# A change to a kernel

A Trainium2 kernel in raw Bass. Each change is traced through the code before it is run; then its result is given, and at the end why.

## The inputs

From the reference program:

~~~python
kernel_name = 'mk_xattn_ffn_d2_seqx_r8_7a8386'
~~~

The reference program's inputs, by name, type and shape:

~~~text
x: float32 [8, 128, 128]
ctx_768: float32 [8, 128, 96]
L0_xattn_Wq: float32 [128, 512]
L0_xattn_Wk: float32 [96, 512]
L0_xattn_Wv: float32 [96, 512]
L0_xattn_Wo: float32 [512, 128]
L0_xattn_bo: float32 [128]
L0_ffn_Wg: float32 [128, 8]
L0_ffn_W1: float32 [8, 128, 256]
L0_ffn_W2: float32 [8, 128, 256]
L0_ffn_W3: float32 [8, 256, 128]
L1_xattn_Wq: float32 [128, 128]
L1_xattn_bq: float32 [128]
L1_xattn_Wk: float32 [96, 128]
L1_xattn_bk: float32 [128]
L1_xattn_Wv: float32 [96, 128]
L1_xattn_bv: float32 [128]
L1_xattn_Wo: float32 [128, 128]
L1_xattn_bo: float32 [128]
L1_ffn_k0: bool [256, 512]
L1_ffn_k1: bool [512, 512]
L1_ffn_k2: bool [512, 128]
L1_ffn_s0: float32 []
L1_ffn_s1: float32 []
L1_ffn_s2: float32 []
~~~

## The kernel

This version passes the check below. Parts that the changes do not touch are left out, as marked.

~~~python
from contextlib import ExitStack
import concourse.bass as bass
from concourse import mybir
F32 = mybir.dt.float32
F32R = mybir.dt.float32r
I32 = mybir.dt.int32
U32 = mybir.dt.uint32
U8 = mybir.dt.uint8
ALU = mybir.AluOpType
ACT = mybir.ActivationFunctionType
X = mybir.AxisListType.X
P = 128
NB = 8
NP = NB // 2
TG = 512
NT = NB * P // TG
C = 128
CK = 96
CK1 = CK + 1
H0, D0 = 8, 64
I0 = H0 * D0
NC0 = I0 // P
E = 8
HID = 256
NH = HID // P
H1, D1 = 16, 8
NG = 4
NS = 4
VW = 32
F1, F2 = 512, 512
EPS = 1e-5
RSQRT_SEED = 0x5F3759DF
def f32(ap):
    return ap.bitcast(F32)
def program(nc, a, out):
    with ExitStack() as ctx:
        def sb(name, shape, dt=F32):
            return ctx.enter_context(nc.sbuf_tensor(name, shape, dt))
        def sem(name):
            return ctx.enter_context(nc.semaphore(name))
# ... lines 41 to 47 left out
        ctxT_hi = sb("ctxT_hi", [CK1, NB * P], F32R)
        ctxT_lo = sb("ctxT_lo", [CK1, NB * P], F32R)
# ... lines 50 to 84 left out
        top = sb("top", [P, NB, 8])
# ... lines 86 to 90 left out
        gs = sb("gs", [P, NB])
# ... lines 92 to 100 left out
        wk1 = sb("wk1", [CK1, C])
        wk1_hi, wk1_lo = wk0_hi, wk0_lo
# ... lines 103 to 110 left out
        row_i = sb("row_i", [P, 1], I32)
        bit_i = sb("bit_i", [P, 3], I32)
        is_lo = sb("is_lo", [P, 3])
        sign = sb("sign", [P, 3])
        part = sb("part", [P, 2, TG], F32R)
        k_st = sb("k_st", [P, NG, NB * P], F32R)
        h_a = sb("h_a", [P, 2, NG, TG], F32R)
# ... lines 118 to 128 left out
        scale = sb("scale", [P, 3])
        scale2 = sb("scale2", [P, 3])
        h_c = sb("h_c", [P, 2, F1 // P, TG], F32R)
        uT = kT0[:, 0:2, :].rearrange("p t (c n) -> p t c n", c=NH)
        silu = kT0[:, 2, :].rearrange("p (c n) -> p c n", c=NH)
        relu = kT0[:, :, :].rearrange("p t (c n) -> p (t c) n", c=2)
        lgT = kT0[0:E, 3, :]
        v1 = v0[:, :, 0:C]
        v_a = qo[:, :, :, :].rearrange("p z a (b h d) -> p (z a b) h d", h=H1, d=VW)
        q_all = h_c[:, :, :, :].rearrange("p s k n -> p (s k n)").rearrange("p (g n) -> p g n", g=NG)
        top_w = probs[:, :, :, :].rearrange("p s h k -> p s (h k)")[:, :, 0:TG].rearrange("p s (g m) -> p s g m", g=NG)
        q_sh = h_a[:, 0, 0:2, :]
        p1T = probsT[:, :, :, :].rearrange("p a (r g) q -> p a r g q", r=2)
        h_b = k_st[:, :, :].rearrange("p (s g) (u n) -> p s (g u) n", s=2, u=2)
        D_ORDER = ([(0, 0, m) for m in range(4)] + [(1, 0, 0), (1, 0, 1), (1, 0, 2), (0, 1, 0), (0, 1, 1), (0, 1, 2),
                    (0, 1, 3), (1, 0, 3)] + [(1, 1, m) for m in range(4)] + [(2, 0, 0), (2, 1, 0)])
# ... lines 145 to 147 left out
        ps = ctx.enter_context(nc.psum_tensor("ps", [P, 8, 512], F32))
        D_POOL = (0, 2, 8)
        D_BANK = (1, 0, 2, 3, 4, 5)
        ND = len(D_BANK)
        def lo_count(n):
            return sum((m in D_POOL) == (n in D_POOL) for m in range(n + 1))
        M0 = 6
        NK1 = 2 * NP
        LN_BANK = ((M0, 5), (4, M0 + 1), (3, M0 + 1), (0, M0 + 1))
        S_BANK, E_BANK, W_BANK = 0, 2, 4
        def q_bank(n):
            return n if n < NG else 5 + 2 * (n % 2)
        def t_bank(b):
            return 5 if b < NB - 1 else M0
        def o_cols(b):
            return (W_BANK, 0) if b < NB - 1 else (M0, P)
# ... lines 164 to 167 left out
        const_ok, zeros_ok, split_w0, split_w1, masks = (sem(n) for n in (
            "const_ok", "zeros_ok", "split_w0", "split_w1", "masks"))
# ... lines 170 to 172 left out
        ln_st, ln_mv, ln_nw, ln_seed, ln_rs, ln_nm, ln_xn, ln_ps, ln_hi, ln_lo = (sem(n) for n in (
            "ln_st", "ln_mv", "ln_nw", "ln_seed", "ln_rs", "ln_nm", "ln_xn", "ln_ps", "ln_hi", "ln_lo"))
        xb0, xb1 = sem("xb0"), sem("xb1")
        a_q_ps, a_qe, a_qo, a_s, a_max, a_exp, a_pt_ps, a_pt_v, a_pt_a, a_o, a_rs, a_norm, a_oT, a_wo, a_x = (
            sem("a_" + n) for n in ("q_ps", "qe", "qo", "s", "max", "exp", "pt_ps", "pt_v", "pt_a", "o", "rs", "norm",
                                    "oT", "wo", "x"))
        g_T, g_lT, g_ps, g_lg, g_top, g_idx, g_f, g_d, g_e, g_s, g_w, g_pick, g_sel, g_ok = (
            sem("g_" + n) for n in ("T", "lT", "ps", "lg", "top", "idx", "f", "d", "e", "s", "w", "pick", "sel", "ok"))
        b_hi, b_lo, b_h, b_g, b_silu, b_u, b_y, b_acc = (
            sem("b_" + n) for n in ("hi", "lo", "h", "g", "silu", "u", "y", "acc"))
        k1_ps, k1_part, k1_st, v1_ps, v1_ok = (sem(n) for n in ("k1_ps", "k1_part", "k1_st", "v1_ps", "v1_ok"))
        c_q_ps, c_part, c_q, c_v, c_s, c_max, c_w, c_qa, c_st, c_exp, c_o, c_ov, c_ovT, c_rs, c_norm, \
            c_oT_ps, c_oT, c_wo, c_x = (
                sem("c_" + n) for n in ("q_ps", "part", "q", "v", "s", "max", "w", "qa", "st", "exp", "o",
                                        "ov", "ovT", "rs", "norm", "oT_ps", "oT", "wo", "x"))
        d_w, d_ps, d_relu_a, d_relu_v, d_yT, d_hi, d_lo, d_lo_p, d_y, d_yT_ps, d_x = (
            sem("d_" + n) for n in ("w", "ps", "relu_a", "relu_v", "yT", "hi", "lo", "lo_p", "y", "yT_ps", "x"))
        A = a
        def stacked(ap):
            return ap[:, :].rearrange("c (h p d) -> c h p d", p=NS, d=D1)
        def repeated(ap):
            return ap[:, :].rearrange("c (h d) -> c h d", d=D1).unsqueeze(2).to_broadcast([ap.shape[0], H1, NS, D1])
        def row(ap, n):
            return ap.rearrange("(o c) -> o c", o=1).to_broadcast([n, ap.shape[0]])
        block = ctx.enter_context(nc.Block())
        @block.sync
        def _(sp):
            sp.dma_start(ctx_sb[:, :, :], A["ctx_768"].rearrange("b t c -> t b c")).then_inc(ld_ctx, 16)
            sp.dma_start(wv0[:, :], A["L0_xattn_Wv"]).then_inc(ld_v0, 16)
            sp.dma_start(x_sb[:, :, :], A["x"].rearrange("b t c -> t b c")).then_inc(ld_x, 16)
            for dst, src in ((wk0, A["L0_xattn_Wk"]), (wq0, A["L0_xattn_Wq"]),
                             (wo0[:, :, :], A["L0_xattn_Wo"].rearrange("(k p) c -> p k c", p=P)),
# ... lines 205 to 211 left out
            for dst, src in ((k0_i[:, :, :], A["L1_ffn_k0"].rearrange("(k p) c -> p k c", p=P)),
# ... lines 213 to 215 left out
                             (scale[:, 2:3], row(A["L1_ffn_s2"], P))):
                sp.dma_start(dst, src).then_inc(ld_d, 16)
            def load_up(e, buf):
                sp.dma_start(w12[:, buf, 0:HID], A["L0_ffn_W1"][bass.ds(e, 1)].rearrange("o p h -> p (o h)")).then_inc(ld_up[buf], 16)
                sp.dma_start(w12[:, buf, HID:2 * HID], A["L0_ffn_W2"][bass.ds(e, 1)].rearrange("o p h -> p (o h)")).then_inc(ld_up[buf], 16)
            def load_down(e, buf):
                sp.dma_start(w3[:, buf, :, :], A["L0_ffn_W3"][bass.ds(e, 1)].rearrange("o (k p) c -> p (o k) c", p=P)).then_inc(ld_down[buf], 16)
            sp.wait_ge(split_w0, 2)
            for buf in range(2):
                load_up(buf, buf)
                load_down(buf, buf)
            with sp.Fori(1, E // 2) as i:
                for buf in range(2):
                    sp.wait_ge(b_lo, i * 2 + (buf - 1))
                    load_up(i * 2 + buf, buf)
                    sp.wait_ge(b_y, i * 4 + (2 * buf - 2))
                    load_down(i * 2 + buf, buf)
            for t in range(NT):
                sp.wait_ge(d_x, t + 1)
                sp.dma_start(out[t * 4:t * 4 + 4].rearrange("b t c -> t b c"),
                             fin[:, t, :].rearrange("p (b c) -> p b c", c=C)).then_inc(stored, 16)
            sp.wait_ge(stored, 16 * NT)
        @block.gpsimd
        def _(pool):
            step = [0]
            def chain(ins):
                step[0] += 1
                ins.then_inc(pool_step, 1)
                pool.wait_ge(pool_step, step[0])
            def ln_root(s, t):
                pool.wait_ge(ln_seed, s)
                bs = slice(4 * t, 4 * t + 4)
                v, y, h, z = ve[:, bs], rs[:, bs], nt[:, bs], nu[:, bs]
                chain(pool.tensor_tensor(h, y, y, ALU.mult))
                chain(pool.tensor_tensor(h, h, v, ALU.mult))
                chain(pool.tensor_scalar(z, h, -10.0 / 3, None, ALU.add))
                chain(pool.tensor_tensor(z, z, h, ALU.mult))
                chain(pool.tensor_scalar(z, z, 5.0, None, ALU.add))
                chain(pool.tensor_tensor(y, z, y, ALU.mult))
                chain(pool.tensor_tensor(h, y, y, ALU.mult))
                chain(pool.tensor_tensor(h, h, v, ALU.mult))
                chain(pool.tensor_scalar(h, h, -0.5 * 0.375 ** 3, 1.5 * 0.375, ALU.mult, ALU.add))
                pool.tensor_tensor(y, h, y, ALU.mult).then_inc(ln_rs, 1)
            def ln_scale(s, t):
                pool.wait_ge(ln_rs, s)
                for b in range(4 * t, 4 * t + 4):
                    pool.tensor_scalar(xn[:, b, :], x_sb[:, b, :], meanvar[:, b, 0:1], rs[:, b:b + 1],
                                       ALU.subtract, ALU.mult).then_inc(ln_xn, 1)
# ... lines 264 to 275 left out
            for w, hi, lo in ((wk0, wk0_hi, wk0_lo), (wq0, wq0_hi, wq0_lo)):
                rows = w.shape[0]
                chain(pool.tensor_copy(hi[0:rows, :], w))
                pool.tensor_tensor(lo[0:rows, :], w, f32(hi[0:rows, :]), ALU.subtract).then_inc(split_w0, 1)
            pool.wait_ge(ld_x, 16)
            for b in range(NB):
                pool.wait_ge(ln_xn, b + 1)
                pool.tensor_tensor(x_sb[:, b, :], x_sb[:, b, :], bo0[:, :], ALU.add).then_inc(xb0, 1)
            pool.wait_ge(ld_w1, 16 * 8)
            def split_repeated(w, hi, lo):
                chain(pool.tensor_copy(stacked(hi), repeated(w)))
                chain(pool.tensor_tensor(stacked(lo), repeated(w), stacked(f32(hi)), ALU.subtract))
                chain(pool.memset(stacked(f32(hi))[:, :, NS - 1, :], 0.0))
                pool.memset(stacked(f32(lo))[:, :, NS - 1, :], 0.0).then_inc(split_w1, 1)
            pool.wait_ge(k0_ps, NC0 * NT)
            split_repeated(wk1, wk1_hi, wk1_lo)
            pool.wait_ge(split_w1, 1)
            chain(pool.memset(stacked(f32(wk1_hi))[CK:CK1, :, NS - 1, 0:1], 1.0))
            pool.memset(f32(ones_r[:, :]), 1.0).then_inc(split_w1, 1)
            pool.memset(f32(bq1_s[:, :]), 0.0).then_inc(split_w1, 1)
            def split_expert(e, buf):
                pool.wait_ge(ld_up[buf], (e - buf) * 16 + 32)
                if not isinstance(e, int) or e >= 2:
                    pool.wait_ge(b_g, e * 4 - 4)
                pool.tensor_tensor(w12_hi[:, buf, :], w12[:, buf, :], zero[:, :].to_broadcast([P, 2 * HID]),
                                   ALU.add).then_inc(b_hi, 1)
                pool.wait_ge(b_hi, e + 1)
                pool.tensor_tensor(w12_lo[:, buf, :], w12[:, buf, :], f32(w12_hi[:, buf, :]), ALU.subtract).then_inc(b_lo, 1)
            split_expert(0, 0)
            split_expert(1, 1)
            pool.wait_ge(ld_d, 16 * 6)
            pool.tensor_scalar(d1_w[:, :, :], k1_u[:, :, :], 2.0, -1.0, ALU.mult, ALU.add).then_inc(d_w, 1)
            pool.tensor_scalar(d2_w[:, :, :], k2_u[:, :, :], 2.0, -1.0, ALU.mult, ALU.add).then_inc(d_w, 1)
            pool.wait_ge(a_q_ps, 2 * NP)
            split_repeated(wq1, wq1_hi, wq1_lo)
            ln_root(1, 0)
            pool.wait_ge(a_wo, NB)
            with pool.Fori(1, E // 2) as i:
                for buf in range(2):
                    split_expert(i * 2 + buf, buf)
            pool.memset(top_w, 0.0).then_inc(zeros_ok, 1)
            chain(pool.memset(qo[:, :, :, :], 0.0))
            chain(pool.memset(v_a[:, :, :, D1:D1 + 1], 1.0))
            pool.wait_ge(v1_ok, NT)
            pool.tensor_copy(v_a[:, :, :, 0:D1], v1.rearrange("p b (h d) -> p b h d", d=D1)).then_inc(c_v, 1)
            for b in range(NB):
                if b == 4:
# ... lines 323 to 337 left out
        def _(pe):
            def keep_clock(n, bank):
                for _ in range(2 * n):
                    pe.matmul(ps[:, bank, 0:P], ones[:, 0:1].to_broadcast([P, P]), ones[:, :], start=True, stop=True)
            def split3(dst, w_hi, w_lo, x_hi, x_lo, start=True, stop=True):
                pe.matmul(dst, w_hi, x_hi, start=start, stop=False)
                pe.matmul(dst, w_hi, x_lo, start=False, stop=False)
                return pe.matmul(dst, w_lo, x_hi, start=False, stop=stop)
            def ln_transposes(s, t):
                for k in range(4):
                    pe.wait_ge(ln_xn, NB * s + 4 * t + k + 1)
                    ins = pe.transpose(ps[:, LN_BANK[s][t], k * P:(k + 1) * P], xn[:, 4 * t + k, :], ident[:, :])
                ins.then_inc(ln_ps, 1)
# ... lines 351 to 365 left out
            def k0_keys(t, k, bank):
                sl = slice(t * TG, (t + 1) * TG)
                split3(ps[:, bank, :], wk0_hi[0:CK, k * P:(k + 1) * P], wk0_lo[0:CK, k * P:(k + 1) * P],
                       ctxT_hi[0:CK, sl], ctxT_lo[0:CK, sl]).then_inc(k0_ps, 1)
# ... lines 370 to 379 left out
            def a_queries(p):
                for m in range(2):
                    for k in (2 * m, 2 * m + 1):
                        ins = split3(ps[:, M0 + m, (k % 2) * 2 * P:(k % 2 + 1) * 2 * P],
                                     wq0_hi[:, k * P:(k + 1) * P], wq0_lo[:, k * P:(k + 1) * P],
                                     xT_hi[:, bass.ds(p * 2 * P, 2 * P)], xT_lo[:, bass.ds(p * 2 * P, 2 * P)])
                    ins.then_inc(a_q_ps, 1)
            def a_scores(p, j):
                for h in range(H0):
                    if j == 0 and h % 4 == 0:
                        pe.wait_ge(a_qe if h == 0 else a_qo, p + 1)
                    rows, k = slice(h % 2 * D0, (h % 2 + 1) * D0), h // 2
                    b = p * 2 + j
                    ins = pe.matmul(ps[:, 2 * j + h % 2, k * P:(k + 1) * P], q0[rows, k, j * P:(j + 1) * P],
                                    kT0[rows, k, b * P:(b + 1) * P], start=True, stop=True)
                ins.then_inc(a_s, 1)
# ... lines 396 to 415 left out
            def a_out(p, j, last):
                bank = (M0 if last else 4) + j
                pe.wait_ge(a_oT, p * 2 + j + 1)
                for k in range(NC0):
                    ins = pe.matmul(ps[:, bank, 0:C], oT[:, j, k * P:(k + 1) * P], wo0[:, k, :],
                                    start=(k == 0), stop=(k == NC0 - 1))
                ins.then_inc(a_wo, 1)
            def a_step(p, first, last):
                if not last:
                    if first:
                        pe.wait_ge(k0_ok_v, 5)
                    a_queries(p + 1)
                    if not first:
                        pe.wait_ge(a_x, p * 2)
                    a_probs_turn(p, 0)
                    a_scores(p + 1, 0)
                else:
                    pe.wait_ge(a_x, p * 2)
                    a_probs_turn(p, 0)
                    for t in range(NT):
                        for b in range(4):
                            bs = (4 * t + b) * P
                            ins = pe.matmul(ps[:, t, b * C:(b + 1) * C], ctxT[:, bs:bs + P], wv1[:, :],
                                            start=True, stop=True)
                        ins.then_inc(v1_ps, 1)
                a_probs_turn(p, 1)
                a_values(p, 0)
                if not last:
                    a_scores(p + 1, 1)
                a_values(p, 1)
                if last:
                    ln_transposes(1, 0)
                a_out(p, 0, last)
                a_out(p, 1, last)
# ... lines 450 to 456 left out
            a_scores(0, 0)
            pe.wait_ge(ln_lo, NT)
            pe.wait_ge(ln_hi, NT)
            k0_keys(1, 1, 5)
            a_scores(0, 1)
            k0_keys(1, 2, M0)
            k0_keys(1, 3, M0 + 1)
            a_step(0, True, False)
            for p in range(1, NP - 1):
                a_step(p, False, False)
            a_step(NP - 1, False, True)
            def k1_keys(i, m):
                for k in range(2):
                    gs, cols = slice((2 * m + k) * P, (2 * m + k + 1) * P), bass.ds(i * 2 * P, 2 * P)
                    ins = split3(ps[:, M0 + m, k * 2 * P:(k + 1) * 2 * P], wk1_hi[:, gs], wk1_lo[:, gs],
                                 ctxT_hi[:, cols], ctxT_lo[:, cols])
                ins.then_inc(k1_ps, 1)
            pe.wait_ge(masks, 4)
            def gate_logits(t):
                split3(ps[0:E, 5 - t, :], wg_hi[:, :], wg_lo[:, :],
                       xT_hi[:, t * TG:(t + 1) * TG], xT_lo[:, t * TG:(t + 1) * TG]).then_inc(g_T, 1)
            def b_hidden(q, buf, t, chunks=range(NH)):
                for c in chunks:
                    v = q * NH + c
                    if not (isinstance(q, int) and q == 0):
                        pe.wait_ge(b_u, v - 1)
                    sl = slice(t * TG, (t + 1) * TG)
                    for half, bank, s in ((0, c, b_h), (HID, 2 + c, b_g)):
                        w = slice(half + c * P, half + (c + 1) * P)
                        split3(ps[:, bank, :], w12_hi[:, buf, w], w12_lo[:, buf, w],
                               xT_hi[:, sl], xT_lo[:, sl]).then_inc(s, 1)
            def b_down(q, slot, buf, i):
                pe.wait_ge(ld_down[buf], i * 16 + 16)
                pe.wait_ge(b_u, q * NH + NH)
                for k in range(4):
                    for c in range(NH):
                        ins = pe.matmul(ps[:, 4 + slot, k * C:(k + 1) * C], uT[:, slot, c, k * P:(k + 1) * P],
                                        w3[:, buf, c, :], start=(c == 0), stop=(c == NH - 1))
                ins.then_inc(b_y, 1)
            pe.wait_ge(ln_lo, 2 + 1)
            pe.wait_ge(b_lo, 1)
            pe.wait_ge(v1_ok, NT)
            b_hidden(0, 0, 0)
            gate_logits(0)
            ln_transposes(1, 1)
            pe.wait_ge(split_w1, 4)
            k1_keys(0, 0)
            keep_clock(3, 4)
            pe.wait_ge(ln_lo, 2 * NT)
            gate_logits(1)
            b_hidden(1, 0, 1, (0,))
            pe.wait_ge(g_lT, NT)
            for b in range(NB):
                ins = pe.transpose(ps[:, 5, b * E:(b + 1) * E], lgT[:, b * P:(b + 1) * P], ident[0:E, 0:E])
            ins.then_inc(g_ps, 1)
            b_hidden(1, 0, 1, (1,))
            def b_pair(i, last):
                b_down(i * 4, 0, 0, i)
                pe.wait_ge(b_lo, i * 2 + 2)
                b_hidden(i * 4 + 2, 1, 0)
                b_down(i * 4 + 1, 1, 0, i)
                b_hidden(i * 4 + 3, 1, 1)
                k1_keys(i, 1)
                b_down(i * 4 + 2, 0, 1, i)
                pe.wait_ge(b_lo, i * 2 + 3)
                b_hidden(i * 4 + 4, 0, 0)
                b_down(i * 4 + 3, 1, 1, i)
                if last:
                    pe.wait_ge(b_lo, E)
                    b_hidden(i * 4 + 5, 1, 0)
                else:
                    b_hidden(i * 4 + 5, 0, 1)
                k1_keys(i + 1, 0)
            with pe.Fori(0, NP - 2) as i:
                b_pair(i, False)
            b_pair(NP - 2, True)
            q = 2 * E - 4
            b_down(q, 0, 0, NP - 1)
            b_hidden(q + 2, 0, 1)
            b_down(q + 1, 1, 1, NP - 1)
            b_hidden(q + 3, 1, 1)
            b_down(q + 2, 0, 0, NP - 1)
            b_down(q + 3, 1, 1, NP - 1)
            keep_clock(3, M0 + 1)
            ln_transposes(2, 0)
            k1_keys(NP - 1, 1)
            keep_clock(4, M0)
            def c_queries(n):
                g, t = n % NG, n // NG
                bank = q_bank(n)
                pe.wait_ge(ln_lo, 2 * NT + t + 1)
                pe.wait_ge(ln_hi, 2 * NT + t + 1)
                if n >= NG + 2:
                    pe.wait_ge(c_q, n - 1)
                gs, sl = slice(g * P, (g + 1) * P), slice(t * TG, (t + 1) * TG)
                split3(ps[:, bank, :], wq1_hi[:, gs], wq1_lo[:, gs], xT_hi[:, sl], xT_lo[:, sl], stop=False)
                pe.matmul(ps[:, bank, :], bq1_s[:, gs], ones_r[:, :], start=False, stop=True).then_inc(c_q_ps, 1)
            def c_scores(b, a):
                if a == 0 and b in (0, 4):
# ... lines 556 to 704 left out
        def _(act):
            def table(function):
                act.activation(warm[:, :], zero[:, :], function)
            def ln_hi_copy(s, t):
                act.wait_ge(ln_ps, NT * s + t + 1)
                sl = slice(t * TG, (t + 1) * TG)
                act.activation(xT_hi[:, sl], ps[:, LN_BANK[s][t], :], ACT.Copy).then_inc(ln_hi, 1)
# ... lines 712 to 727 left out
            def a_query_copy(n):
                act.wait_ge(a_q_ps, n + 2)
                act.activation(q0[:, 2:4, :], ps[:, M0 + 1, :].rearrange("p (k t) -> p k t", k=2), ACT.Copy,
                               scale=D0 ** -0.5).then_inc(a_qo, 1)
            def a_exp_heads(p, j):
                act.wait_ge(a_max, p * 2 + j + 1)
                for h in range(H0):
                    ins = act.activation(probs[:, j, h, :], ps[:, 2 * j + h % 2, (h // 2) * P:(h // 2 + 1) * P], ACT.Exp,
                                         bias=negmax[:, j, h:h + 1], scale=1.0, accum_out=sums[:, j, h:h + 1])
                ins.then_inc(a_exp, 1)
            def a_oT_copy(p, j):
                act.wait_ge(a_o, p * 2 + j + 1)
                act.activation(oT[:, j, :], ps[:, M0 + j, :], ACT.Copy).then_inc(a_oT, 1)
            def a_probsT_copy(p, j):
                act.wait_ge(a_pt_ps, p * 2 + j + 1)
                for m in range(j, 2):
                    act.activation(probsT[:, j, 4 * m:4 * m + 4, :].rearrange("p h k -> p (h k)"), ps[:, 4 + m, :],
                                   ACT.Copy).then_inc(a_pt_a, 1)
            def a_step(p, last):
                if not last:
                    a_query_copy(p * 2 + 2)
                a_probsT_copy(p, 0)
                a_probsT_copy(p, 1)
                if not last:
                    a_exp_heads(p + 1, 0)
                a_oT_copy(p, 0)
                a_oT_copy(p, 1)
                if last:
                    for k in range(NT):
                        act.wait_ge(v1_ps, k + 1)
                        act.activation(v1[:, 4 * k:4 * k + 4, :], ps[:, k, :].rearrange("p (b c) -> p b c", c=C),
                                       ACT.Copy).then_inc(v1_ok, 1)
                    ln_hi_copy(1, 0)
                else:
                    a_exp_heads(p + 1, 1)
# ... lines 763 to 771 left out
            def b_silu_step(q):
                for c in range(NH):
                    v = q * NH + c
                    act.wait_ge(b_h, v + 1)
                    if not (isinstance(q, int) and q == 0):
                        act.wait_ge(b_u, v - 1)
                    act.activation(silu[:, c, :], ps[:, c, :], ACT.Silu).then_inc(b_silu, 1)
            def k1_signed(i, m):
                act.wait_ge(k1_ps, i * 2 + (m + 1))
                act.activation(part[:, m, :], ps[:, M0 + m, :], ACT.Copy, scale=sign[:, 1:2]).then_inc(k1_part, 1)
            def gate_copy(t):
                act.wait_ge(g_T, t + 1)
                act.activation(lgT[:, t * TG:(t + 1) * TG], ps[0:E, 5 - t, :], ACT.Copy).then_inc(g_lT, 1)
            b_silu_step(0)
            ln_hi_copy(1, 1)
            gate_copy(0)
            gate_copy(1)
            b_silu_step(1)
            act.wait_ge(masks, 10)
            k1_signed(0, 0)
            act.wait_ge(g_d, 1)
            act.activation(gw[:, 1, :], gd[:, :], ACT.Sigmoid).then_inc(g_w, 1)
            table(ACT.Silu)
            with act.Fori(0, NP - 1) as i:
                b_silu_step(i * 4 + 2)
                b_silu_step(i * 4 + 3)
                k1_signed(i, 1)
                b_silu_step(i * 4 + 4)
                b_silu_step(i * 4 + 5)
                k1_signed(i + 1, 0)
            b_silu_step(2 * E - 2)
            b_silu_step(2 * E - 1)
            table(ACT.Exp)
            def c_query_signed(n):
                act.wait_ge(c_q_ps, n + 1)
                if n >= 2:
                    act.wait_ge(c_q, n - 1)
                else:
                    act.wait_ge(k1_st, NK1 - 1 + n)
                act.activation(part[:, n % 2, :], ps[:, q_bank(n), :], ACT.Copy,
                               scale=sign[:, 0:1]).then_inc(c_part, 1)
            ln_hi_copy(2, 0)
            k1_signed(NP - 1, 1)
            for n in range(NG):
                c_query_signed(n)
            def c_exp_half(b, a):
                act.wait_ge(c_st, 2 * b + a + 1)
                act.activation(p1T[:, a, :, :, :].rearrange("p r g q -> p r (g q)"), ps[:, E_BANK:E_BANK + 2, :], ACT.Exp,
                               scale=D1 ** -0.5).then_inc(c_exp, 1)
            def c_tail(b, stage):
                if stage == 0:
                    act.wait_ge(c_o, 2 * b + 2)
                    act.activation(ov[:, :], ps[:, M0 + b % 2, :], ACT.Copy).then_inc(c_ov, 1)
                else:
                    act.wait_ge(c_oT_ps, b + 1)
                    act.activation(o1T[:, :], ps[:, t_bank(b), 0:P], ACT.Copy).then_inc(c_oT, 1)
# ... lines 828 to 877 left out
        def _(dve):
            nwt = [0]
            def ln_stats(b):
                dve.bn_stats(stats[:, b:b + 1, :].rearrange("p o s -> p (o s)") if isinstance(b, int) else
                             stats[:, bass.ds(b, 1), :].rearrange("p o s -> p (o s)"),
                             x_sb[:, b, :] if isinstance(b, int) else
                             x_sb[:, bass.ds(b, 1), :].rearrange("p o c -> p (o c)")).then_inc(ln_st, 1)
            def newton(ins):
                nwt[0] += 1
                ins.then_inc(ln_nw, 1)
                dve.wait_ge(ln_nw, nwt[0])
            def ln_moments(s, t):
                for b in range(4 * t, 4 * t + 4):
                    dve.wait_ge(ln_st, NB * s + b + 1)
                    dve.bn_aggr(meanvar[:, b, :], stats[:, b, :]).then_inc(ln_mv, 1)
            def ln_guess(s, t):
                bs = slice(4 * t, 4 * t + 4)
                ln_moments(s, t)
                dve.wait_ge(ln_mv, NB * s + 4 * t + 4)
                newton(dve.tensor_scalar(ve[:, bs], meanvar[:, bs, 1], EPS, None, ALU.add))
                newton(dve.tensor_scalar(nt[:, bs].bitcast(I32), ve[:, bs].bitcast(I32), 1, None, ALU.logical_shift_right))
                ins = dve.tensor_scalar(rs[:, bs].bitcast(I32), nt[:, bs].bitcast(I32), -1.0, float(RSQRT_SEED), ALU.mult, ALU.add)
                return ins
            def ln_seed_pool(s, t):
                ln_guess(s, t).then_inc(ln_seed, 1)
            def ln_root(s, t):
                bs = slice(4 * t, 4 * t + 4)
                newton(ln_guess(s, t))
                newton(dve.tensor_tensor(nt[:, bs], rs[:, bs], rs[:, bs], ALU.mult))
                newton(dve.tensor_tensor(nu[:, bs], nt[:, bs], ve[:, bs], ALU.mult))
                newton(dve.scalar_tensor_tensor(nt[:, bs], nu[:, bs], -10.0 / 3, nu[:, bs], ALU.add, ALU.mult))
                newton(dve.scalar_tensor_tensor(rs[:, bs], nt[:, bs], 5.0, rs[:, bs], ALU.add, ALU.mult))
                newton(dve.tensor_tensor(nt[:, bs], rs[:, bs], rs[:, bs], ALU.mult))
                newton(dve.scalar_tensor_tensor(nu[:, bs], nt[:, bs], -0.5 * 0.375 ** 3, ve[:, bs], ALU.mult, ALU.mult))
                newton(dve.scalar_tensor_tensor(rs[:, bs], nu[:, bs], 1.5 * 0.375, rs[:, bs], ALU.add, ALU.mult))
            def ln_scale(t):
                for b in range(4 * t, 4 * t + 4):
                    dve.tensor_scalar(xn[:, b, :], x_sb[:, b, :], meanvar[:, b, 0:1], rs[:, b:b + 1],
                                      ALU.subtract, ALU.mult).then_inc(ln_xn, 1)
            def ln_low(s, t):
                dve.wait_ge(ln_hi, NT * s + t + 1)
                sl = slice(t * TG, (t + 1) * TG)
                dve.tensor_tensor(xT_lo[:, sl], ps[:, LN_BANK[s][t], :], f32(xT_hi[:, sl]), ALU.subtract).then_inc(ln_lo, 1)
# ... lines 921 to 931 left out
            def k0_copy(t, k, bank):
                dve.wait_ge(k0_ps, NC0 * t + k + 1)
                dve.tensor_copy(kT0[:, k, t * TG:(t + 1) * TG], ps[:, bank, :]).then_inc(k0_ok_v, 1)
# ... lines 935 to 937 left out
            def small_weights():
                dve.wait_ge(ld_d, 16 * 6)
                dve.tensor_tensor(d0_w[:, :], k0_u[:, 0, :], k0_u[:, 1, :], ALU.subtract).then_inc(d_w, 1)
                dve.tensor_scalar(scale2[:, :], scale[:, :], 2.0, None, ALU.mult).then_inc(masks, 1)
                dve.wait_ge(masks, 1)
                dve.tensor_scalar(scale2[:, 0:1], scale2[:, 0:1], 2.0, None, ALU.mult).then_inc(masks, 1)
                dve.wait_ge(ld_w0, 16 * 5)
                dve.tensor_copy(wg_hi[:, :], wg[:, :]).then_inc(masks, 1)
                dve.wait_ge(masks, 3)
                dve.tensor_tensor(wg_lo[:, :], wg[:, :], f32(wg_hi[:, :]), ALU.subtract).then_inc(masks, 1)
            def stack_masks():
                dve.wait_ge(const_ok, 4)
                dve.tensor_scalar(bit_i[:, 0:1], row_i[:, :], 4, 1, ALU.logical_shift_right, ALU.bitwise_and).then_inc(masks, 1)
                dve.tensor_scalar(bit_i[:, 1:2], row_i[:, :], 3, 3, ALU.logical_shift_right, ALU.bitwise_and).then_inc(masks, 1)
                dve.tensor_scalar(bit_i[:, 2:3], row_i[:, :], 0, 1, ALU.logical_shift_right, ALU.bitwise_and).then_inc(masks, 1)
                dve.wait_ge(masks, 7)
                dve.tensor_copy(is_lo[:, :], bit_i[:, :]).then_inc(masks, 1)
                dve.wait_ge(masks, 8)
                dve.tensor_scalar(is_lo[:, 1:2], is_lo[:, 1:2], 1.0, None, ALU.is_equal).then_inc(masks, 1)
                dve.wait_ge(masks, 9)
                dve.tensor_scalar(sign[:, :], is_lo[:, :], -2.0, 1.0, ALU.mult, ALU.add).then_inc(masks, 1)
                dve.wait_ge(masks, 10)
                dve.wait_ge(ld_w1, 16 * 8)
                dve.tensor_scalar(bq1_r[:, :], bq1[:, :], sign[0:2, 2:3], None, ALU.mult).then_inc(masks, 1)
                dve.wait_ge(masks, 11)
                dve.scalar_tensor_tensor(bq1_p[:, :], bq1[:, :], is_lo[0:2, 2:3], f32(bq1_r[:, :]), ALU.mult, ALU.add).then_inc(masks, 1)
                dve.wait_ge(masks, 12)
                dve.wait_ge(split_w1, 4)
                dve.tensor_copy(stacked(bq1_s[0:2, :])[:, :, 0:NS - 1, :], repeated(bq1_p)[:, :, 0:NS - 1, :]).then_inc(masks, 1)
            def a_query_copy(n):
                dve.wait_ge(a_q_ps, n + 1)
                dve.tensor_scalar(q0[:, 0:2, :], ps[:, M0, :].rearrange("p (k t) -> p k t", k=2), D0 ** -0.5, None,
                                  ALU.mult).then_inc(a_qe, 1)
            def a_rowmax(p, j):
                dve.wait_ge(a_s, p * 2 + j + 1)
                dve.tensor_reduce(negmax[:, j, :].rearrange("p (h a) -> p a h", a=2),
                                  ps[:, 2 * j:2 * j + 2, :].rearrange("p a (h k) -> p a h k", k=P),
                                  X, ALU.max, negate=True).then_inc(a_max, 1)
            def a_probsT_copy(p):
                dve.wait_ge(a_pt_ps, p * 2 + 2)
                dve.tensor_copy(probsT[:, 1, 0:4, :].rearrange("p h k -> p (h k)"), ps[:, 4, :]).then_inc(a_pt_v, 1)
            def a_normalise(p, j):
                dve.wait_ge(a_exp, p * 2 + j + 1)
                dve.reciprocal(rsum[:, j, :], sums[:, j, :]).then_inc(a_rs, 1)
                dve.wait_ge(a_rs, p * 2 + j + 1)
                dve.tensor_tensor(probs[:, j, :, :], probs[:, j, :, :],
                                  rsum[:, j, :].unsqueeze(2).to_broadcast([P, H0, P]), ALU.mult).then_inc(a_norm, 1)
            def a_residual(p, j, last):
                dve.wait_ge(a_wo, p * 2 + j + 1)
                xs = x_sb[:, bass.ds(p * 2 + j, 1), :].rearrange("p o c -> p (o c)")
                dve.tensor_tensor(xs, ps[:, (M0 if last else 4) + j, 0:C], xs, ALU.add).then_inc(a_x, 1)
            def a_step(p, first, last):
                if not last:
                    a_query_copy(p * 2 + 2)
                if last:
                    ln_seed_pool(1, 0)
                a_normalise(p, 1)
                if not last:
                    a_rowmax(p + 1, 0)
                    a_probsT_copy(p)
                if not first:
                    for j in range(2):
                        dve.wait_ge(a_x, p * 2 + (j - 1))
                        ln_stats(p * 2 + (j - 2))
                if last:
                    a_probsT_copy(p)
                    dve.wait_ge(ln_rs, 1)
                    ln_scale(0)
                else:
                    a_rowmax(p + 1, 1)
                    a_normalise(p + 1, 0)
                a_residual(p, 0, last)
                if last:
                    ln_low(1, 0)
                a_residual(p, 1, last)
# ... lines 1013 to 1032 left out
            def b_gate(q, slot):
                for c in range(NH):
                    v = q * NH + c
                    dve.wait_ge(b_silu, v + 1)
                    dve.wait_ge(b_g, v + 1)
                    dve.tensor_tensor(uT[:, slot, c, :], ps[:, 2 + c, :], silu[:, c, :], ALU.mult).then_inc(b_u, 1)
            def b_add(q, slot, e, t, before):
                dve.wait_ge(b_y, q + 1)
                dve.wait_ge(b_acc, before)
                for k in range(4):
                    b = 4 * t + k
                    ins = dve.scalar_tensor_tensor(x_sb[:, b, :], ps[:, 4 + slot, k * C:(k + 1) * C],
                                                   comb[:, bass.ds(e, 1), b:b + 1].rearrange("p o b -> p (o b)"),
                                                   x_sb[:, b, :], ALU.mult, ALU.add)
                ins.then_inc(b_acc, 1)
            def k1_stack(i, m):
                dve.wait_ge(k1_part, i * 2 + (m + 1))
                dve.scalar_tensor_tensor(k_st[:, 2 * m:2 * m + 2, bass.ds(i * 2 * P, 2 * P)],
                                         ps[:, M0 + m, :].rearrange("p (g n) -> p g n", g=2), is_lo[:, 1:2],
                                         f32(part[:, m, :]).rearrange("p (g n) -> p g n", g=2),
                                         ALU.mult, ALU.add).then_inc(k1_st, 1)
            b_gate(0, 0)
            stack_masks()
            dve.wait_ge(g_ps, 1)
            dve.tensor_copy(lg[:, :, :].rearrange("p b e -> p (b e)"), ps[:, 5, 0:NB * E]).then_inc(g_lg, 1)
            dve.wait_ge(g_lg, 1)
            for b in range(NB):
                dve.max(top[:, b, :], lg[:, b, :]).then_inc(g_top, 1)
            for b in range(NB):
                dve.wait_ge(g_top, b + 1)
                dve.max_index(topi[:, b, :], top[:, b, :], lg[:, b, :]).then_inc(g_idx, 1)
            dve.wait_ge(g_top, NB)
            dve.tensor_tensor(gd[:, :], top[:, :, 1], top[:, :, 0], ALU.subtract).then_inc(g_d, 1)
            dve.wait_ge(g_idx, NB)
            dve.tensor_copy(topf[:, :, :], topi[:, :, :]).then_inc(g_f, 1)
# ... lines 1068 to 1072 left out
            for k in range(2):
                dve.tensor_tensor(pick[:, k, :, :], iota_e[:, :, :], topf[:, :, k:k + 1].to_broadcast([P, NB, E]),
                                  ALU.is_equal).then_inc(g_pick, 1)
            for k in range(2):
                dve.wait_ge(g_pick, k + 1)
                dve.tensor_tensor(picked[:, k, :, :], pick[:, k, :, :], gw[:, k, :].unsqueeze(2).to_broadcast([P, NB, E]),
                                  ALU.mult).then_inc(g_sel, 1)
            dve.wait_ge(g_sel, 2)
            for t in range(NT):
                bs = slice(4 * t, 4 * t + 4)
                dve.tensor_tensor(comb[:, :, bs].rearrange("p e b -> p b e"), picked[:, 0, bs, :], picked[:, 1, bs, :],
                                  ALU.add).then_inc(b_acc, 1)
            k1_stack(0, 0)
            with dve.Fori(0, NP - 1) as i:
                q, e = i * 4, i * 2
                b_add(q, 0, e, 0, q + 1)
                b_gate(q + 2, 0)
                b_add(q + 1, 1, e, 1, q + 2)
                b_gate(q + 3, 1)
                k1_stack(i, 1)
                b_add(q + 2, 0, e + 1, 0, q + 3)
                b_gate(q + 4, 0)
                b_add(q + 3, 1, e + 1, 1, q + 4)
                b_gate(q + 5, 1)
                k1_stack(i + 1, 0)
            q = 2 * E - 4
            b_add(q, 0, E - 2, 0, q + 1)
            b_gate(q + 2, 0)
            b_add(q + 1, 1, E - 1, 0, q + 3)
            dve.wait_ge(b_acc, q + 4)
            for b in range(4):
                ln_stats(b)
            b_gate(q + 3, 1)
            ln_root(2, 0)
            b_add(q + 2, 0, E - 2, 1, q + 3)
            ln_scale(0)
            b_add(q + 3, 1, E - 1, 1, q + 5)
            ln_low(2, 0)
            k1_stack(NP - 1, 1)
            dve.wait_ge(b_acc, q + 6)
            for b in range(4, NB):
                ln_stats(b)
            def c_query_stack(n):
                g, t = n % NG, n // NG
                dve.wait_ge(c_part, n + 1)
                dve.scalar_tensor_tensor(q_all[:, g, t * TG:(t + 1) * TG], ps[:, q_bank(n), :],
                                         is_lo[:, 0:1], f32(part[:, n % 2, :]), ALU.mult, ALU.add).then_inc(c_q, 1)
            ln_seed_pool(2, 1)
            def c_top(b, a):
                dve.wait_ge(c_s, 2 * b + a + 1)
                top = top_w[:, b % 2, :, :].rearrange("p g (r m) -> p r g m", r=4)[:, 2 * a:2 * a + 2, :, 3 * D1]
                dve.tensor_reduce(top, ps[:, S_BANK:S_BANK + 2, :].rearrange("p r (g k) -> p r g k", g=NG), X, ALU.max,
                                  negate=True).then_inc(c_max, 1)
            def c_shift(b):
                dve.wait_ge(c_w, b + 1)
                dve.tensor_tensor(q_sh[:, b % 2, :].rearrange("p (g q) -> p g q", g=NG),
                                  ps[:, W_BANK, :].rearrange("p (g q) -> p g q", g=NG),
                                  f32(q_all[:, :, b * P:(b + 1) * P]), ALU.add).then_inc(c_qa, 1)
            def c_normalise(b):
                dve.wait_ge(c_ovT, b + 1)
# ... lines 1133 to 1140 left out
            def c_residual(b):
                dve.wait_ge(c_wo, b + 1)
                ob, oc = o_cols(b)
                dve.tensor_tensor(x_sb[:, b, :], ps[:, ob, oc:oc + C], x_sb[:, b, :], ALU.add).then_inc(c_x, 1)
                dve.wait_ge(c_x, b + 1)
                ln_stats(b)
# ... lines 1147 to 1170 left out
            def d_whole(n):
                dve.wait_ge(d_hi, n + 1)
                if n >= ND + 4:
                    dve.wait_ge(d_lo, lo_count(n - ND))
                layer = D_ORDER[n][0]
                dve.tensor_scalar(relu[:, n % ND, :], ps[:, D_BANK[n % ND], :], scale2[:, layer:layer + 1], 0.0,
                                  ALU.mult, ALU.max).then_inc(d_relu_v, 1)
            def d_low(n):
                layer, t, m = D_ORDER[n]
                h = h_at[layer, t]
                dve.wait_ge(d_hi, n + 1)
                dve.wait_ge(d_relu_a if n % 2 == 0 else d_relu_v, n // 2 + 1)
                dve.tensor_tensor(h[:, 1, m, :], relu[:, n % ND, :], f32(h[:, 0, m, :]), ALU.subtract).then_inc(d_lo, 1)
# ... lines 1184 to 1211 left out
_INS = ['x', 'ctx_768', 'L0_xattn_Wq', 'L0_xattn_Wk', 'L0_xattn_Wv', 'L0_xattn_Wo', 'L0_xattn_bo', 'L0_ffn_Wg',
# ... lines 1213 to 1215 left out
def kernel(**inputs):
# ... lines 1217 to 1222 left out
    for name in _INS:
# ... lines 1224 to 1228 left out
        args[name] = nc.dram_tensor(f"in_{name}", v.shape, _mybir.dt.from_np(v.dtype), kind="ExternalInput").ap()
    shape = inputs['x'].shape
    out = nc.dram_tensor("out_0", shape, _mybir.dt.float32, kind="ExternalOutput").ap()
# ... lines 1232 to 1235 left out
~~~

## The check

Each version is built for the chip and then run in the instruction-level simulator with its race detector on. The run must end, and the outputs must be finite and agree with the reference within bounds. A version can fail by a data race, a semaphore race, a deadlock, NaN or inf, wrong values, a read of memory that it has not written, or a refusal by the build. The simulator fills memory that was never written with NaN and refuses most reads of bytes that still belong to an earlier tile.

## Change 1, to the kernel above

~~~diff
--- before.py
+++ after.py
@@ -135,6 +135,7 @@
         lgT = kT0[0:E, 3, :]
         v1 = v0[:, :, 0:C]
         v_a = qo[:, :, :, :].rearrange("p z a (b h d) -> p (z a b) h d", h=H1, d=VW)
+        k1_hi, k1_lo = (h_a[:, 0, 2 * i:2 * i + 2, :].rearrange("p k n -> p (k n)") for i in range(2))
         q_all = h_c[:, :, :, :].rearrange("p s k n -> p (s k n)").rearrange("p (g n) -> p g n", g=NG)
         top_w = probs[:, :, :, :].rearrange("p s h k -> p s (h k)")[:, :, 0:TG].rearrange("p s (g m) -> p s g m", g=NG)
         q_sh = h_a[:, 0, 0:2, :]
@@ -152,7 +153,7 @@
         def lo_count(n):
             return sum((m in D_POOL) == (n in D_POOL) for m in range(n + 1))
         M0 = 6
-        NK1 = 2 * NP
+        NK1 = 16 * NG * 3
         LN_BANK = ((M0, 5), (4, M0 + 1), (3, M0 + 1), (0, M0 + 1))
         S_BANK, E_BANK, W_BANK = 0, 2, 4
         def q_bank(n):
@@ -180,7 +181,8 @@
             sem("g_" + n) for n in ("T", "lT", "ps", "lg", "top", "idx", "f", "d", "e", "s", "w", "pick", "sel", "ok"))
         b_hi, b_lo, b_h, b_g, b_silu, b_u, b_y, b_acc = (
             sem("b_" + n) for n in ("hi", "lo", "h", "g", "silu", "u", "y", "acc"))
-        k1_ps, k1_part, k1_st, v1_ps, v1_ok = (sem(n) for n in ("k1_ps", "k1_part", "k1_st", "v1_ps", "v1_ok"))
+        k1_ps, k1_h, k1_l, k1_fill, k1_st, v1_ps, v1_ok = (
+            sem(n) for n in ("k1_ps", "k1_h", "k1_l", "k1_fill", "k1_st", "v1_ps", "v1_ok"))
         c_q_ps, c_part, c_q, c_v, c_s, c_max, c_w, c_qa, c_st, c_exp, c_o, c_ov, c_ovT, c_rs, c_norm, \
             c_oT_ps, c_oT, c_wo, c_x = (
                 sem("c_" + n) for n in ("q_ps", "part", "q", "v", "s", "max", "w", "qa", "st", "exp", "o",
@@ -189,7 +191,7 @@
             sem("d_" + n) for n in ("w", "ps", "relu_a", "relu_v", "yT", "hi", "lo", "lo_p", "y", "yT_ps", "x"))
         A = a
         def stacked(ap):
-            return ap[:, :].rearrange("c (h p d) -> c h p d", p=NS, d=D1)
+            return ap[:, :].rearrange("c (h d p) -> c h p d", p=NS, d=D1)
         def repeated(ap):
             return ap[:, :].rearrange("c (h d) -> c h d", d=D1).unsqueeze(2).to_broadcast([ap.shape[0], H1, NS, D1])
         def row(ap, n):
@@ -224,6 +226,12 @@
             for buf in range(2):
                 load_up(buf, buf)
                 load_down(buf, buf)
+            sp.wait_ge(k1_fill, 1)
+            sp.wait_ge(k1_h, NT)
+            sp.wait_ge(k1_l, NT)
+            for g in range(NG):
+                for p, made in ((0, k1_hi), (1, k1_lo), (2, k1_hi)):
+                    sp.dma_start(f32(k_st[p::NS, g, :]), f32(made[32 * g:32 * g + 32, :])).then_inc(k1_st, 16)
             with sp.Fori(1, E // 2) as i:
                 for buf in range(2):
                     sp.wait_ge(b_lo, i * 2 + (buf - 1))
@@ -288,9 +296,9 @@
                 chain(pool.memset(stacked(f32(hi))[:, :, NS - 1, :], 0.0))
                 pool.memset(stacked(f32(lo))[:, :, NS - 1, :], 0.0).then_inc(split_w1, 1)
             pool.wait_ge(k0_ps, NC0 * NT)
-            split_repeated(wk1, wk1_hi, wk1_lo)
+            chain(pool.tensor_copy(wk1_hi[:, 0:C], wk1[:, :]))
+            pool.tensor_tensor(wk1_lo[:, 0:C], wk1[:, :], f32(wk1_hi[:, 0:C]), ALU.subtract).then_inc(split_w1, 1)
             pool.wait_ge(split_w1, 1)
-            chain(pool.memset(stacked(f32(wk1_hi))[CK:CK1, :, NS - 1, 0:1], 1.0))
             pool.memset(f32(ones_r[:, :]), 1.0).then_inc(split_w1, 1)
             pool.memset(f32(bq1_s[:, :]), 0.0).then_inc(split_w1, 1)
             def split_expert(e, buf):
@@ -310,6 +318,9 @@
             split_repeated(wq1, wq1_hi, wq1_lo)
             ln_root(1, 0)
             pool.wait_ge(a_wo, NB)
+            pool.wait_ge(masks, 9)
+            pool.tensor_copy(k_st[:, :, :].rearrange("p g n -> p (g n)"),
+                             is_lo[:, 1:2].to_broadcast([P, NG * NB * P])).then_inc(k1_fill, 1)
             with pool.Fori(1, E // 2) as i:
                 for buf in range(2):
                     split_expert(i * 2 + buf, buf)
@@ -465,12 +476,9 @@
             for p in range(1, NP - 1):
                 a_step(p, False, False)
             a_step(NP - 1, False, True)
-            def k1_keys(i, m):
-                for k in range(2):
-                    gs, cols = slice((2 * m + k) * P, (2 * m + k + 1) * P), bass.ds(i * 2 * P, 2 * P)
-                    ins = split3(ps[:, M0 + m, k * 2 * P:(k + 1) * 2 * P], wk1_hi[:, gs], wk1_lo[:, gs],
-                                 ctxT_hi[:, cols], ctxT_lo[:, cols])
-                ins.then_inc(k1_ps, 1)
+            def k1_keys(t):
+                sl = slice(t * TG, (t + 1) * TG)
+                split3(ps[:, M0 + t, :], wk1_hi[:, 0:C], wk1_lo[:, 0:C], ctxT_hi[:, sl], ctxT_lo[:, sl]).then_inc(k1_ps, 1)
             pe.wait_ge(masks, 4)
             def gate_logits(t):
                 split3(ps[0:E, 5 - t, :], wg_hi[:, :], wg_lo[:, :],
@@ -500,10 +508,11 @@
             gate_logits(0)
             ln_transposes(1, 1)
             pe.wait_ge(split_w1, 4)
-            k1_keys(0, 0)
+            k1_keys(0)
             keep_clock(3, 4)
             pe.wait_ge(ln_lo, 2 * NT)
             gate_logits(1)
+            k1_keys(1)
             b_hidden(1, 0, 1, (0,))
             pe.wait_ge(g_lT, NT)
             for b in range(NB):
@@ -516,7 +525,6 @@
                 b_hidden(i * 4 + 2, 1, 0)
                 b_down(i * 4 + 1, 1, 0, i)
                 b_hidden(i * 4 + 3, 1, 1)
-                k1_keys(i, 1)
                 b_down(i * 4 + 2, 0, 1, i)
                 pe.wait_ge(b_lo, i * 2 + 3)
                 b_hidden(i * 4 + 4, 0, 0)
@@ -526,7 +534,6 @@
                     b_hidden(i * 4 + 5, 1, 0)
                 else:
                     b_hidden(i * 4 + 5, 0, 1)
-                k1_keys(i + 1, 0)
             with pe.Fori(0, NP - 2) as i:
                 b_pair(i, False)
             b_pair(NP - 2, True)
@@ -539,7 +546,7 @@
             b_down(q + 3, 1, 1, NP - 1)
             keep_clock(3, M0 + 1)
             ln_transposes(2, 0)
-            k1_keys(NP - 1, 1)
+            keep_clock(3, M0)
             keep_clock(4, M0)
             def c_queries(n):
                 g, t = n % NG, n // NG
@@ -776,9 +783,9 @@
                     if not (isinstance(q, int) and q == 0):
                         act.wait_ge(b_u, v - 1)
                     act.activation(silu[:, c, :], ps[:, c, :], ACT.Silu).then_inc(b_silu, 1)
-            def k1_signed(i, m):
-                act.wait_ge(k1_ps, i * 2 + (m + 1))
-                act.activation(part[:, m, :], ps[:, M0 + m, :], ACT.Copy, scale=sign[:, 1:2]).then_inc(k1_part, 1)
+            def k1_high(t):
+                act.wait_ge(k1_ps, t + 1)
+                act.activation(k1_hi[:, t * TG:(t + 1) * TG], ps[:, M0 + t, :], ACT.Copy).then_inc(k1_h, 1)
             def gate_copy(t):
                 act.wait_ge(g_T, t + 1)
                 act.activation(lgT[:, t * TG:(t + 1) * TG], ps[0:E, 5 - t, :], ACT.Copy).then_inc(g_lT, 1)
@@ -787,18 +794,16 @@
             gate_copy(0)
             gate_copy(1)
             b_silu_step(1)
-            act.wait_ge(masks, 10)
-            k1_signed(0, 0)
+            for t in range(NT):
+                k1_high(t)
             act.wait_ge(g_d, 1)
             act.activation(gw[:, 1, :], gd[:, :], ACT.Sigmoid).then_inc(g_w, 1)
             table(ACT.Silu)
             with act.Fori(0, NP - 1) as i:
                 b_silu_step(i * 4 + 2)
                 b_silu_step(i * 4 + 3)
-                k1_signed(i, 1)
                 b_silu_step(i * 4 + 4)
                 b_silu_step(i * 4 + 5)
-                k1_signed(i + 1, 0)
             b_silu_step(2 * E - 2)
             b_silu_step(2 * E - 1)
             table(ACT.Exp)
@@ -806,12 +811,11 @@
                 act.wait_ge(c_q_ps, n + 1)
                 if n >= 2:
                     act.wait_ge(c_q, n - 1)
-                else:
-                    act.wait_ge(k1_st, NK1 - 1 + n)
+                elif n == 0:
+                    act.wait_ge(masks, 10)
                 act.activation(part[:, n % 2, :], ps[:, q_bank(n), :], ACT.Copy,
                                scale=sign[:, 0:1]).then_inc(c_part, 1)
             ln_hi_copy(2, 0)
-            k1_signed(NP - 1, 1)
             for n in range(NG):
                 c_query_signed(n)
             def c_exp_half(b, a):
@@ -947,13 +951,13 @@
                 dve.tensor_tensor(wg_lo[:, :], wg[:, :], f32(wg_hi[:, :]), ALU.subtract).then_inc(masks, 1)
             def stack_masks():
                 dve.wait_ge(const_ok, 4)
-                dve.tensor_scalar(bit_i[:, 0:1], row_i[:, :], 4, 1, ALU.logical_shift_right, ALU.bitwise_and).then_inc(masks, 1)
-                dve.tensor_scalar(bit_i[:, 1:2], row_i[:, :], 3, 3, ALU.logical_shift_right, ALU.bitwise_and).then_inc(masks, 1)
+                dve.tensor_scalar(bit_i[:, 0:1], row_i[:, :], 1, 1, ALU.logical_shift_right, ALU.bitwise_and).then_inc(masks, 1)
+                dve.tensor_scalar(bit_i[:, 1:2], row_i[:, :], 0, 31, ALU.logical_shift_right, ALU.bitwise_and).then_inc(masks, 1)
                 dve.tensor_scalar(bit_i[:, 2:3], row_i[:, :], 0, 1, ALU.logical_shift_right, ALU.bitwise_and).then_inc(masks, 1)
                 dve.wait_ge(masks, 7)
                 dve.tensor_copy(is_lo[:, :], bit_i[:, :]).then_inc(masks, 1)
                 dve.wait_ge(masks, 8)
-                dve.tensor_scalar(is_lo[:, 1:2], is_lo[:, 1:2], 1.0, None, ALU.is_equal).then_inc(masks, 1)
+                dve.tensor_scalar(is_lo[:, 1:2], is_lo[:, 1:2], float(NS - 1), None, ALU.is_equal).then_inc(masks, 1)
                 dve.wait_ge(masks, 9)
                 dve.tensor_scalar(sign[:, :], is_lo[:, :], -2.0, 1.0, ALU.mult, ALU.add).then_inc(masks, 1)
                 dve.wait_ge(masks, 10)
@@ -1045,12 +1049,10 @@
                                                    comb[:, bass.ds(e, 1), b:b + 1].rearrange("p o b -> p (o b)"),
                                                    x_sb[:, b, :], ALU.mult, ALU.add)
                 ins.then_inc(b_acc, 1)
-            def k1_stack(i, m):
-                dve.wait_ge(k1_part, i * 2 + (m + 1))
-                dve.scalar_tensor_tensor(k_st[:, 2 * m:2 * m + 2, bass.ds(i * 2 * P, 2 * P)],
-                                         ps[:, M0 + m, :].rearrange("p (g n) -> p g n", g=2), is_lo[:, 1:2],
-                                         f32(part[:, m, :]).rearrange("p (g n) -> p g n", g=2),
-                                         ALU.mult, ALU.add).then_inc(k1_st, 1)
+            def k1_low(t):
+                dve.wait_ge(k1_h, t + 1)
+                sl = slice(t * TG, (t + 1) * TG)
+                dve.tensor_tensor(k1_lo[:, sl], ps[:, M0 + t, :], f32(k1_hi[:, sl]), ALU.subtract).then_inc(k1_l, 1)
             b_gate(0, 0)
             stack_masks()
             dve.wait_ge(g_ps, 1)
@@ -1082,19 +1084,18 @@
                 bs = slice(4 * t, 4 * t + 4)
                 dve.tensor_tensor(comb[:, :, bs].rearrange("p e b -> p b e"), picked[:, 0, bs, :], picked[:, 1, bs, :],
                                   ALU.add).then_inc(b_acc, 1)
-            k1_stack(0, 0)
+            for t in range(NT):
+                k1_low(t)
             with dve.Fori(0, NP - 1) as i:
                 q, e = i * 4, i * 2
                 b_add(q, 0, e, 0, q + 1)
                 b_gate(q + 2, 0)
                 b_add(q + 1, 1, e, 1, q + 2)
                 b_gate(q + 3, 1)
-                k1_stack(i, 1)
                 b_add(q + 2, 0, e + 1, 0, q + 3)
                 b_gate(q + 4, 0)
                 b_add(q + 3, 1, e + 1, 1, q + 4)
                 b_gate(q + 5, 1)
-                k1_stack(i + 1, 0)
             q = 2 * E - 4
             b_add(q, 0, E - 2, 0, q + 1)
             b_gate(q + 2, 0)
@@ -1108,7 +1109,6 @@
             ln_scale(0)
             b_add(q + 3, 1, E - 1, 1, q + 5)
             ln_low(2, 0)
-            k1_stack(NP - 1, 1)
             dve.wait_ge(b_acc, q + 6)
             for b in range(4, NB):
                 ln_stats(b)
@@ -1120,7 +1120,7 @@
             ln_seed_pool(2, 1)
             def c_top(b, a):
                 dve.wait_ge(c_s, 2 * b + a + 1)
-                top = top_w[:, b % 2, :, :].rearrange("p g (r m) -> p r g m", r=4)[:, 2 * a:2 * a + 2, :, 3 * D1]
+                top = top_w[:, b % 2, :, :].rearrange("p g (r m) -> p r g m", r=4)[:, 2 * a:2 * a + 2, :, NS - 1]
                 dve.tensor_reduce(top, ps[:, S_BANK:S_BANK + 2, :].rearrange("p r (g k) -> p r g k", g=NG), X, ALU.max,
                                   negate=True).then_inc(c_max, 1)
             def c_shift(b):
~~~

### Trace

1. The diff, hunk by hunk.
   - `k1_hi`, `k1_lo`: views [128, 1024] over `h_a[:, 0, 0:2]` and `h_a[:, 0, 2:4]`.
   - `NK1`: from 8 to 16*4*3 = 192.
   - Semaphores: `k1_part` removed; `k1_h`, `k1_l`, `k1_fill` added.
   - `stacked`: column order (h p d) becomes (h d p).
   - SP: three waits, then 12 DMAs from `k1_hi`/`k1_lo` to `k_st[p::NS, g, :]`, each adding 16 to `k1_st`.
   - Pool: `wk1` is split plainly into columns 0:C; the 1.0 memset goes; `k_st` is filled from `is_lo[:, 1:2]`.
   - PE: `k1_keys(t)` into bank 6+t, called twice before the loop; loop calls removed; `keep_clock(3, M0)` added.
   - ACT: `k1_high` replaces `k1_signed`; `c_query_signed` waits on `masks` at n = 0.
   - DVE: bit masks changed, `k1_low` replaces `k1_stack`, `c_top` writes column `NS - 1`.

2. Is the new row layout consistent? Column = 32h + 4d + p. For group g, row 32h' + 4d + p, so `k_st[p::4, g]` entry j is 8h' + d. The source row is 32g + j = 8(4g + h') + d, the plain `wk1` column of that head and dimension. For g=0, p=0, j=9: destination partition 36 = 32 + 4, head 1, d=1; source row 9, the same. For g=3, p=2, j=31: partition 126, source row 127. It agrees.

3. Are the masks right? `is_lo[:, 0]` is now (row >> 1) & 1, set for p = 2 and 3. Queries then give hi for p = 0, 1 and ps - hi for p = 2. Keys are hi, lo, hi. The products are hi*hi, hi*lo, lo*hi, as before. `is_lo[:, 1]` is (row & 31) == 3, which is d=0, p=3. The fill puts 1 on rows 3, 35, 67, 99 and 0 on the other p=3 rows. `c_top` writes m = 3 in each block of 32, the same row. Query row p=3 is zero because `split_repeated(wq1, ...)` clears `NS - 1` and `bq1_s` copies only `0:NS - 1`. So the extra row adds nothing until the shift is added. `sign[:, 1:2]` has no reader left in the printed lines.

4. Do operands stay legal? `stacked` yields free strides 32, 1, 4 with counts 16, 4, 8: three free dims, as many as the broadcast input already has. The partition step of 4 occurs only in a DMA, in dim 0; the skill's DMA page takes the partition from dim 0. The compute operands step one row. Each side is viewed as fp32 through `f32`, so no cast is asked of the SP queue, where the skill forbids one. The data were already rounded by f32r writes of ACT and DVE. The fill writes f32r from a [P, 1] broadcast of 4096, from SBUF, with no PSUM on Pool.

5. Semaphore sums. `split_w1`: wk1 low 1, ones 2, `bq1_s` 3, wq1 4; PE and DVE wait for 4. `masks`: four from `small_weights`, bits 5 to 7, copy 8, `is_equal` 9, sign 10. Pool's 9 covers the `is_equal` write, and ACT's 10 covers `sign`. `k1_h` and `k1_l` reach 2 each; SP waits for `NT` = 2. `k1_st` ends at 12*16 = 192 = `NK1`. Twelve DMAs share one semaphore, which the skill's DMA page warns about for intermediate counts; 192 needs every engine's last increment, so a wait at the full total is sound. The consuming wait lies in left-out PE lines (`c_scores` is partly left out); `NK1` has no printed user now, so its place cannot be read.

6. PSUM banks. `k1_keys(0)` takes bank 6, after the wait `ln_lo` >= 3. `ln_low(1, 0)` comes after `a_residual(p, 0, last)` on DVE's FIFO, so that reader of bank 6 is done. `k1_keys(1)` takes bank 7. Could it overwrite `ln_transposes(1, 1)`, which also uses bank 7? It stands after `pe.wait_ge(ln_lo, 2 * NT)`; `ln_low(1, 1)` is the last reader and itself follows `ln_hi`. Closed. ACT reads bank 6+t, then DVE reads it after `k1_h` >= t+1, so the two never read one bank together; ACT on bank 7 with DVE on bank 6 is harmless. The next PE writes there are `keep_clock(3, M0+1)` and `keep_clock(3, M0)`, after `b_down` waits on `b_u` from gates that DVE runs in the loop, behind both `k1_low`. ACT's reads precede `k1_l` through `k1_h`.

7. Can the queues lock? SP now stalls before loading experts 2 onward. It needs `k1_fill`: Pool needs `a_wo` = 8 and `masks` 9, with `split_expert(0, 0)` and `split_expert(1, 1)` already issued. `masks` 9 needs `b_gate(0, 0)`, expert 0 only. `k1_l` needs DVE's pre-loop code, expert 0 only: PE runs `b_hidden(0, 0, 0)` and `b_hidden(1, 0, 1)`, with buffer 0 loaded earlier. ACT reaches `k1_high` after `b_silu_step(1)`, which needs `b_u` up to 2 from `b_gate(0, 0)`. Then ACT waits for `g_d`, produced by DVE before `k1_low`. Nothing in the chain needs expert 2, so SP gets through.

8. Who owns `h_a` meanwhile? `k1_high` and `k1_low` write it first in the printed lines. `q_sh`, over `k1_hi`, is next written by `c_shift`, which waits for `c_w`; that follows `c_max`, hence `c_s`, hence scores that read `k_st`. With the scores gated on `k1_st` 192, the DMA reads of `k1_hi` and `k1_lo` are over. D's writes to `h_a` come later still.

9. `k_st`: Pool's fill, then `k1_fill`, then SP's DMAs on disjoint partition sets, then `k1_st`. Rows p=3 are ordered for PE along the same chain. The fill on Pool reads `is_lo` column 1, not rewritten after `masks` 9.

10. Removed waits. `c_query_signed` at n = 0, 1 waited for `k1_st` because `k1_stack` read `part`. No `k1_stack` remains, so `part[:, 0]` and `part[:, 1]` have no earlier reader; n >= 2 keeps its `c_q` wait. The plain `wk1` split follows `k0_ps` = 8, so the aliased `wk0_hi` has no reader left. Its row 96 meets the ctxT row at index CK as before.

11. Weighing. No fault is found in the printed lines. The riskiest new access is the reuse of `h_a` and `k_st` by 12 strided DMAs; it rests on `NK1` = 192 matching the increments exactly, with the consuming PE wait unseen. The forecast is a pass.

Verdict before the run: it passes the check (chance of passing: 84 in 100).

### Result

The version passed the check. It also gave the right result on a Trainium2 chip.

## Why change 1 passed

A near version failed with a data race:

~~~text
PsumBankConflict: PSUM bank conflict (core 0): Activation READ(ps) and the earlier PE WRITE(ps) both use PSUM bank 7, partitions 0-31, and nothing orders them: the earlier instruction is PE instruction #373 and engine Activation is only synchronized with PE instructions through #367.
Prior Instruction I-816 :  PE Matmult out=[dt.float32@ps_set+3584:[[4096, 128], [1, 512]]] in=[dt.float32r@ctxT_hi_set+512:[[1024, 97], [1, 512]], dt.float32r@wk0_lo_set:[[512, 97], [1, 128]]] start_tensor_calc=False stop_tensor_calc=True tile_size=(128, 128) tile_position=(0, 0)  update:S[k1_ps]++1
[cut]
~~~

From that version to this one:

~~~diff
--- before.py
+++ after.py
@@ -509,9 +509,9 @@
             ln_transposes(1, 1)
             pe.wait_ge(split_w1, 4)
-            for t in range(NT):
-                k1_keys(t)
+            k1_keys(0)
             keep_clock(3, 4)
             pe.wait_ge(ln_lo, 2 * NT)
             gate_logits(1)
+            k1_keys(1)
             b_hidden(1, 0, 1, (0,))
             pe.wait_ge(g_lT, NT)
~~~

The version passes. Its most fragile point is bank 7. `LN_BANK[1][1]` is `M0 + 1`, so `ln_transposes(1, 1)` fills the bank that `k1_keys(1)` overwrites through `ps[:, M0 + t, :]`. ACT reads those transposes in `ln_hi_copy(1, 1)`, then DVE reads them in `ln_low`.

Here `k1_keys(1)` stands behind `pe.wait_ge(ln_lo, 2 * NT)`, value 4. `ln_low(1, 1)` increments `ln_lo` and itself waits for `ln_hi`, so both reads are over.

The near version called both key groups before that wait. Its message names PE #373, writing at element offset 3584 = 7 * 512 of `ps`, that is bank 7 as the message states, with `ctxT_hi` from 512 and an update of `k1_ps`: the last matmul of `k1_keys(1)`. ACT was ordered only through #367, six instructions earlier; two groups of three matmuls fit, so #367 is likely the last transpose and the read likely `ln_hi_copy(1, 1)`.

The rule, from the PSUM page and the message, is that two engines' accesses to one bank and quadrant must be ordered. In the starting kernel only `k1_keys(0, 0)`, on bank 6, stood before the wait; `k1_keys(0, 1)`, on bank 7, came inside `b_pair`, after it. The near version on a chip: not run.

The trace in hindsight. The forecast was right. Step 6 decided it: it asked whether `k1_keys(1)` could overwrite `ln_transposes(1, 1)` in bank 7 and closed this with `pe.wait_ge(ln_lo, 2 * NT)`, the wait whose bypass broke the near version. Step 9 is wrong in one phrase: the twelve DMAs are not all on disjoint partition sets, since the four of one `p` write the same partitions and differ only in the column block `g` of `k_st`. Recounted: 12*16 = 192 for `k1_st`, `masks` 9 after `is_equal`, `split_w1` 4. Steps 5 and 8 leaned on left-out lines: the PE wait that consumes `k1_st`, and the producer of `c_w`. The pass settles in the simulator that scores are ordered after the 12 DMAs and that SP's stall closes no cycle. The final step ranked the DMA reuse above bank 7, though the near run's fault lay in bank 7.

To carry over. When a change moves a matmul to a PSUM bank that earlier transposes also use, check that the PE passes a wait proving every reader of those transposes has finished before the matmul issues; being on the same PE queue as the transposes does not protect their readers.
